# A change to a kernel

A Trainium2 kernel in raw Bass. Each change is traced through the code before it is run; then its result is given, and at the end why.

## The inputs

The reference program's inputs, by name, type and shape:

~~~text
x: float32 [32, 64, 256]
cond_1024: float32 [32, 256]
L0_cond_W_q: float32 [256, 256]
L0_cond_b_q: float32 [256]
L0_cond_W_kv: float32 [256, 512]
L0_cond_b_kv: float32 [512]
L0_cond_no_op_k: float32 [1, 16, 1, 16]
L0_cond_no_op_v: float32 [1, 16, 1, 16]
L0_cond_W_proj: float32 [256, 256]
L0_cond_b_proj: float32 [256]
L0_ffn_router_w: float32 [256, 8]
L0_ffn_router_b: float32 [8]
L0_ffn_w1: float32 [8, 256, 1024]
L0_ffn_b1: float32 [8, 1024]
L0_ffn_w2: float32 [8, 1024, 256]
L0_ffn_b2: float32 [8, 256]
L1_cond_gate_w: float32 [768, 4]
L1_cond_gate_b: float32 [4]
L1_cond_time_w: float32 [256, 8]
L1_cond_time_b: float32 [8]
L1_cond_ew1: float32 [4, 256, 1024]
L1_cond_eb1: float32 [4, 1024]
L1_cond_ew2: float32 [4, 1024, 256]
L1_cond_eb2: float32 [4, 256]
L1_cond_sw1: float32 [256, 1024]
L1_cond_sb1: float32 [1024]
L1_cond_sw2: float32 [1024, 256]
L1_cond_sb2: float32 [256]
L1_ffn_Wr: float32 [256, 8]
L1_ffn_br: float32 [8]
L1_ffn_W1: float32 [8, 256, 1024]
L1_ffn_b1: float32 [8, 1024]
L1_ffn_W2: float32 [8, 1024, 256]
L1_ffn_b2: float32 [8, 256]
L2_cond_Wx: float32 [256, 256]
L2_cond_Wh: float32 [256, 256]
L2_cond_b: float32 [256]
L2_ffn_Wr: float32 [256, 8]
L2_ffn_W1: float32 [8, 256, 1024]
L2_ffn_b1: float32 [8, 1024]
L2_ffn_W2: float32 [8, 1024, 256]
L2_ffn_b2: float32 [8, 256]
L3_cond_w_q: float32 [256, 256]
L3_cond_b_q: float32 [256]
L3_cond_w_k: float32 [256, 256]
L3_cond_b_k: float32 [256]
L3_cond_w_v: float32 [256, 256]
L3_cond_b_v: float32 [256]
L3_cond_w_o: float32 [256, 256]
L3_cond_b_o: float32 [256]
L3_cond_w_f1: float32 [256, 1024]
L3_cond_b_f1: float32 [1024]
L3_cond_w_f2: float32 [1024, 256]
L3_cond_b_f2: float32 [256]
L3_cond_w_ada: float32 [256, 1536]
L3_cond_b_ada: float32 [1536]
L3_ffn_w_gate: float32 [704, 256]
L3_ffn_w_up: float32 [704, 256]
L3_ffn_w_down: float32 [256, 704]
~~~

## The kernel

This version passes the check below. Parts that the changes do not touch are left out, as marked.

~~~python
from contextlib import ExitStack
import numpy as np
import concourse.bass as bass
from concourse import mybir
ALU = mybir.AluOpType
ACT = mybir.ActivationFunctionType
F32 = mybir.dt.float32
BF16 = mybir.dt.bfloat16
I32 = mybir.dt.int32
U32 = mybir.dt.uint32
AX = mybir.AxisListType
P = 128
# ... lines 13 to 32 left out
class Sems:
# ... lines 34 to 38 left out
    def of_pool_dma(self, name):
        return self.kept.enter_context(self.nc.semaphore(name))
# ... lines 41 to 59 left out
def setup_phase(nc, sem, st, x, cond):
    loaded, const0, const1 = sem("setup_loaded"), sem("setup_const0"), sem("setup_const1")
    turned, kept = sem("setup_turned"), sem("setup_kept")
    with nc.sbuf_tensor("cond_rows", [B, D], F32) as cond_rows, \
# ... lines 64 to 115 left out
def l0_cond_phase(nc, sem, st, srcT, dstT, W_q, b_q, W_kv, b_kv, no_op_k, no_op_v, W_proj, b_proj):
    J, G, HH = NB, 4, H // KC
    R = P
    with ExitStack() as mem:
# ... lines 120 to 134 left out
        names = ("rows_in wq_in wkv_in wp_in set0 set1 set2 rows_turned vec_kept wq_turned wqT_kept kv_made diffed dk_made dv_made "
                 "const_made const_kept toward_made toward_kept values_made values_kept scored parted exped summed inverted "
                 "weighed masked out_made out_kept chain").split()
        (rows_in, wq_in, wkv_in, wp_in, set0, set1, set2, rows_turned, vec_kept, wq_turned, wqT_kept, kv_made, diffed, dk_made, dv_made,
         const_made, const_kept, toward_made, toward_kept, values_made, values_kept, scored, parted, exped, summed, inverted,
         weighed, masked, out_made, out_kept, chain) = (sem("l0_" + x) for x in names)
# ... lines 141 to 277 left out
        def _(dve):
            link = Chain(dve, chain)
# ... lines 280 to 326 left out
def dispatch_phase(nc, sem, st, tag, srcT, rows, sums):
# ... lines 328 to 330 left out
    with ExitStack() as mem:
# ... lines 332 to 348 left out
        names = "c0 c1 c2 chain turned kept gates_in mask_in pos_made grouped_made hot_made found_made found_kept rows_made stored".split()
        c0, c1, c2, chain, turned, kept, gates_in, mask_in, pos_made, grouped_made, hot_made, found_made, found_kept, rows_made, stored = (
# ... lines 351 to 413 left out
        def _(dve):
            link = Chain(dve, chain)
# ... lines 416 to 650 left out
class Router:
    def __init__(self, nc, sem, mem, tag, biased):
# ... lines 653 to 662 left out
        self.chain = sem(tag + "_chain")
# ... lines 664 to 709 left out
def l0_router_phase(nc, sem, st, srcT, W, b, w_ada, b_ada, ada_rows):
    with ExitStack() as mem:
# ... lines 712 to 716 left out
        before = sb("before", [P, E8, E8])
# ... lines 718 to 745 left out
        def _(dve):
            link = Chain(dve, r.chain)
# ... lines 748 to 761 left out
def l2_router_phase(nc, sem, st, srcT, W):
# ... lines 763 to 765 left out
    with ExitStack() as mem:
# ... lines 767 to 821 left out
        def _(dve):
            link = Chain(dve, r.chain)
# ... lines 824 to 866 left out
def bias2_phase(nc, sem, st, tag, gates, acc, b2s, accT=None):
    in_, turned, kept = sem(tag + "_in"), sem(tag + "_turned"), sem(tag + "_kept")
    made, moved, added = sem(tag + "_made"), sem(tag + "_moved"), sem(tag + "_added")
    with nc.sbuf_tensor(tag + "_b2", [E8, D], F32) as b2, \
            nc.sbuf_tensor(tag + "_gT", [E8, N], F32) as gT, \
# ... lines 872 to 912 left out
def l1_cond_phase(nc, sem, st, srcT, accT, w1s, w2s, gate_w, gate_b, time_w, time_b, ew1, eb1, ew2, eb2, sw1, sb1, sw2, sb2,
# ... lines 914 to 917 left out
    with ExitStack() as mem:
# ... lines 919 to 933 left out
        above, equal, before = sb("above", [B, E4, E4]), sb("equal", [B, E4, E4]), sb("before", [B, E4, E4])
# ... lines 935 to 946 left out
        names = ("tw_in gate_in b_in const0 const1 silu_done agg_done made shifted exped selected counted listed spread "
                 "columns_set b_turned b_kept shared_hi w1_in w2_in w1_hi w2_hi w1_split w2_split b1_set x_taken x_hi x_ready "
                 "up_done act_done h_ready y_done y_free chain").split()
        (tw_in, gate_in, b_in, const0, const1, silu_done, agg_done, made, shifted, exped, selected, counted, listed, spread,
         columns_set, b_turned, b_kept, shared_hi, w1_in, w2_in, w1_hi, w2_hi, w1_split, w2_split, b1_set, x_taken, x_hi, x_ready,
         up_done, act_done, h_ready, y_done, y_free, chain) = (sem("c1_" + x) for x in names)
# ... lines 953 to 1102 left out
        def _(dve):
            link = Chain(dve, chain)
# ... lines 1105 to 1242 left out
def l1_ffn_phase(nc, sem, st, srcT, accT, w1s, w2s, Wr, br, W1, b1, W2, b2):
# ... lines 1244 to 1248 left out
    with ExitStack() as mem:
# ... lines 1250 to 1271 left out
        names = ("r_in b_in b2_in b_turned b_kept logits_made logits_kept w1_in w2_in w1_hi w2_hi w1_split w2_split x_hi x_ready "
                 "up_done act_done h_ready y_done y_free y_kept gates_set gates_turned gates_kept gates_out mix_used chain").split()
        (r_in, b_in, b2_in, b_turned, b_kept, logits_made, logits_kept, w1_in, w2_in, w1_hi, w2_hi, w1_split, w2_split, x_hi, x_ready,
         up_done, act_done, h_ready, y_done, y_free, y_kept, gates_set, gates_turned, gates_kept, gates_out, mix_used, chain) = (
# ... lines 1276 to 1390 left out
        def _(dve):
            link = Chain(dve, chain)
# ... lines 1393 to 1512 left out
HID = 704
# ... lines 1514 to 1529 left out
GT = GU // P
class QuantWeights:
    def __init__(self, nc, sem, mem, w_gate, w_up, w_down, kept_gu, kept_dn):
        self.w, self.kept_gu, self.kept_dn = (w_gate, w_up, w_down), kept_gu, kept_dn
        self.gu = mem.enter_context(nc.sbuf_tensor("qw_gu", [P, GT, D], F32))
        self.dn = mem.enter_context(nc.sbuf_tensor("qw_dn", [P, KC, HID], F32))
        sb = lambda x, shape: mem.enter_context(nc.sbuf_tensor("qw_" + x, shape, F32))
        self.scale, self.inv, self.m = sb("scale", [P, self.PIECE]), sb("inv", [P, self.PIECE]), sb("m", [P, self.PIECE, QB])
        self.w_in, self.rounded, self.stored, self.chain = (sem(f"qw_{x}") for x in ("w_in", "rounded", "stored", "chain"))
    def load(self, sp):
# ... lines 1540 to 1546 left out
        sp.dma_start(self.dn[:, :, :], w_down.rearrange("(c p) i -> p c i", p=P)).then_inc(w_in, 16)
    PIECE = 22
    def pieces(self, dve):
        link = Chain(dve, self.chain)
        dve.wait_ge(self.w_in, 80)
        gu, dn = (x[:, :, :].rearrange("p j (b q) -> p (j b) q", q=QB) for x in (self.gu, self.dn))
        for i, (blocks, nb) in enumerate(((gu, GT * D // QB), (dn, KC * HID // QB))):
# ... lines 1554 to 1574 left out
    def store(self, sp):
# ... lines 1576 to 1578 left out
        sp.dma_start(self.kept_dn, self.dn[:, :, :].rearrange("p c i -> p (c i)")).then_inc(self.stored, 16)
# ... lines 1580 to 1632 left out
                act.wait_ge(made, s + 1)
                act.activation(h[:, s % 2, :], sums[:, s % 2, 0:KC * C], ACT.Tanh).then_inc(tanhed, 1)
        @block.vector
        def _(dve):
            for s in range(S):
                dve.wait_ge(tanhed, s + 1)
                dve.transpose(dst[:, :, :, s], h[:, s % 2, :].rearrange("p (j c) -> p j c", c=C)).then_inc(kept, 1)
            dve.wait_ge(kept, S)
EPS = 1e-7
MAX_TANH_ARG = float(np.float32(1.0 - 1e-5))
A = float(np.arctanh(MAX_TANH_ARG))
ADA = 6 * D
SH_MSA, SC_MSA, G_MSA, SH_MLP, SC_MLP, G_MLP = (i * D for i in range(6))
HALF = NT // 2
CHUNK = 4
RING = 12
def beta(a, b):
    from math import exp, lgamma
    return exp(lgamma(a) + lgamma(b) - lgamma(a + b))
TO_HEADS = beta(HD / 2, 0.5) / beta(D / 2, 0.5)
def clip_factor(dve, link, n, f, scale=1.0):
    link(dve.tensor_scalar(n, n, EPS, None, ALU.max))
    link(dve.reciprocal(f, n))
    link(dve.scalar_tensor_tensor(out=f, in0=n, scalar=A, in1=f, op0=ALU.min, op1=ALU.mult))
    if scale != 1.0:
        link(dve.tensor_scalar(f, f, scale, None, ALU.mult))
class Modulation:
    def __init__(self, nc, sem, mem):
        sb = lambda name, shape: mem.enter_context(nc.sbuf_tensor("ada_" + name, shape, F32))
        self.w, self.b, self.b1, self.out = sb("w", [P, KC, ADA]), sb("b", [1, ADA]), sb("b1", [1, ADA]), sb("out", [B, ADA])
        self.ps = mem.enter_context(nc.psum_tensor("ada_ps", [P, 3, 512], F32))
        self.w_in, self.b_in, self.raised, self.made, self.kept, self.stored = (
            sem("ada_" + x) for x in "w_in b_in raised made kept stored".split())
    def load(self, sp, w_ada, b_ada):
        sp.dma_start(self.b[:, :], b_ada.unsqueeze(0)).then_inc(self.b_in, 16)
        sp.dma_start(self.w[:, :, :], w_ada.rearrange("(c p) n -> p c n", p=P)).then_inc(self.w_in, 16)
    def raise_scales(self, pool):
        pool.wait_ge(self.b_in, 16)
        for i in range(6):
            at = i * D
            pool.tensor_scalar(self.b1[:, at:at + D], self.b[:, at:at + D], 1.0 if at in (SC_MSA, SC_MLP) else 0.0, None,
                               ALU.add).then_inc(self.raised, 1)
    def products(self, pe, st):
        pe.wait_ge(self.w_in, 16)
        pe.wait_ge(self.raised, 6)
        for i in range(3):
            for k in range(KC):
                pe.matmul(self.ps[0:B, i, :], st.condT[:, k, :], self.w[:, k, i * 512:(i + 1) * 512], start=(k == 0), stop=False)
            pe.matmul(self.ps[0:B, i, :], st.ones[0:1, 0:B], self.b1[:, i * 512:(i + 1) * 512], start=False,
                      stop=True).then_inc(self.made, 1)
    def keep(self, act):
        for i in range(3):
            act.wait_ge(self.made, i + 1)
            act.activation(self.out[:, i * 512:(i + 1) * 512], self.ps[0:B, i, :], ACT.Copy).then_inc(self.kept, 1)
    def store(self, sp, ada_rows):
        sp.wait_ge(self.kept, 3)
        sp.dma_start(ada_rows, self.out[:, :]).then_inc(self.stored, 16)
        sp.wait_ge(self.stored, 16)
def l3_order():
    def attend(t, hi):
        if t + 3 < hi:
            yield "head_scale", t + 3
        if t + 1 < hi:
            yield "score", t + 1
    def attend_turn(t, hi):
        if t + 2 < hi:
            yield "attn_turn", t + 2
    def attend_out(t, lo):
        yield "weigh", t
        if t > lo:
            yield "head_sum", t - 1
    def attend_first(lo):
        for t in range(lo, lo + 3):
            yield "head_scale", t
        yield "attn_turn", lo
        yield "attn_turn", lo + 1
        yield "score", lo
    def narrow(t, parts):
        for p in parts:
            if p == 0:
                yield "qkv_turn", t
            yield "qkv", (t, p)
    def project(ts):
        for t in ts:
            yield "wo_turn", t
            yield "wo", t
    def gated(first):
        for m in range(first, first + HALF):
            yield "gate", m
            if m > first:
                yield "dot", m - 1
        yield "dot", first + HALF - 1
    def moved(ms, stats=True):
        for m in ms:
            yield "move", m
            if stats:
                yield "stats", NT + m
    for n in range(HALF):
        yield "stats", n
    for stage in ("norm_len", "norm_log", "norm_var", "norm_scale"):
        yield stage, 0
    yield "parity", 0
    for n in range(HALF):
        yield "norm", n
        if n in (2, 3):
            yield "qkv_turn", n - 2
    yield "norm_root", 0
    yield "norm_clip", 0
    for t in range(HALF):
        if 2 <= t + 1 < HALF:
            yield "qkv_turn", t + 1
        yield "qkv", (t, 0)
        yield "qkv", (t, 1)
        if t > 0:
            yield "qkv_sum", t - 1
        if t < 2:
            for n in range(4):
                yield "stats", HALF + 4 * t + n
        elif t == 2:
            yield "norm_len", 1
        elif t == 3:
            yield "norm_log", 1
            yield "norm_var", 1
        else:
            if t == 4:
                yield "norm_scale", 1
            yield "norm", HALF + 2 * (t - 4)
            yield "norm", HALF + 2 * (t - 4) + 1
    yield "qkv_sum", HALF - 1
    yield "head_len", 0
    yield "norm_root", 1
    yield "norm_clip", 1
    yield from narrow(HALF, range(3))
    yield "head_fac", 0
    yield from narrow(HALF + 1, range(2))
    yield "qkv_sum", HALF
    yield from narrow(HALF + 1, (2,))
    yield from attend_first(0)
    for t in range(HALF):
        b = t + HALF + 2
        yield from attend(t, HALF)
        if b < NT:
            yield from narrow(b, (0,))
        yield from attend_turn(t, HALF)
        if b < NT:
            yield from narrow(b, (1,))
        yield from attend_out(t, 0)
        if b <= NT:
            yield "qkv_sum", b - 1
        if b < NT:
            yield from narrow(b, (2,))
        if b == NT:
            yield "head_len", 1
        if b == NT + 1:
            yield "head_fac", 1
    yield "head_sum", HALF - 1
    yield "attn_len", 0
    yield from attend_first(HALF)
    yield "attn_fac", 0
    for t in range(HALF, NT):
        i = t - HALF
        yield from attend(t, NT)
        if i == 0:
            for n in range(HALF):
                yield "attn_scale", n
            yield "attn_clip", 0
            yield from project(range(0, 2))
        if i == 1:
# ... lines 1801 to 1912 left out
def l3_cond(nc, sem, st, x, dst, w, ada_rows):
# ... lines 1914 to 1919 left out
    with ExitStack() as mem:
# ... lines 1921 to 1941 left out
        nu2, nu, fu, n2z, nz, xz, th, fy, y2, xy2, a1, a2, dn = (
            sb("m_" + a, [P, NT]) for a in "nu2 nu fu n2z nz xz th fy y2 xy2 a1 a2 dn".split())
        prod = sb("prod", [P, 2, D])
        part = sq_qkv[:, 0:2 * D].rearrange("p (i d) -> p i d", i=2)
        nf2, nf, fac_h = sb("nf2", [P, 2, NT]), sb("nf", [P, NT]), sb("fac_h", [P, NT])
        ps = mem.enter_context(nc.psum_tensor("l3_ps", [P, 8, 512], F32))
        S_BANK, T_BANK, O_BANK = 2, 6, 7
        mod_in, gate_in = ([sem(f"l3_{a}{i}") for i in range(2)] for a in ("mod_in", "gate_in"))
        qkv_in, wo_in, f1_in, f2_in = (sem("l3_" + a) for a in "qkv_in wo_in f1_in f2_in".split())
        chain, squared = sem("l3_chain"), sem("l3_squared")
        stats_done, n2_done, n_rooted, log_in, log_out, var_in, s_rooted, normed, v_done, nv_rooted = (
            sem("l3_" + a) for a in "stats_done n2_done n_rooted log_in log_out var_in s_rooted normed v_done nv_rooted".split())
        q_turned, q_kept, q_made, q_out, q_sq, q_summed, h_tot, nh_rooted, n3_rooted, h_done = (
            sem("l3_" + a) for a in "q_turned q_kept q_made q_out q_sq q_summed h_tot nh_rooted n3_rooted h_done".split())
        c0, a_turned, k_kept, q_masked, v_kept, scored, exped, weighed, o_kept, o_sq, o_summed, o_len, oh_rooted, o_tot, no_rooted, a_done = (
            sem("l3_" + a) for a in ("c0 a_turned k_kept q_masked v_kept scored exped weighed o_kept o_sq o_summed o_len oh_rooted "
                                     "o_tot no_rooted a_done").split())
        wo_turned, wo_kept, wo_made, u_done, nu_rooted = (sem("l3_" + a) for a in "wo_turned wo_kept wo_made u_done nu_rooted".split())
        z_done, dots, nz_rooted, thin, tanhed, weights_done, parted, moved = (
            sem("l3_" + a) for a in "z_done dots nz_rooted thin tanhed weights_done parted moved".split())
        f_turned, f_kept, f_made, hid_done, nf_in, nf_rooted = (
            sem("l3_" + a) for a in "f_turned f_kept f_made hid_done nf_in nf_rooted".split())
        g_turned, g_kept, g_made, y_done = (sem("l3_" + a) for a in "g_turned g_kept g_made y_done".split())
        class Squares:
            def __init__(self):
                self.n, self.of = 0, {}
            def __call__(self, act, src, out, key):
                if self.n >= 2:
                    act.wait_ge(squared, self.n - 1)
                act.activation(trash[:, self.n % 2, 0:src.shape[1]], src, ACT.Square, accum_out=out).then_inc(squared, 1)
                self.n += 1
                self.of[key] = self.n
        counted = {}
        n_squares = 0
        for stage, i in l3_order():
            if stage in ("norm", "wo", "gate", "f1") or stage == "f2" and i[1] == 1:
                n_squares += 1
                counted[stage, i] = n_squares
        block = mem.enter_context(nc.Block())
        @block.sync
        def _(sp):
            def rows(out, c, at, sem_in):
                for a in range(2):
                    first = (c % 4) * CHUNK
                    width = out.shape[2]
                    src = ada_rows.rearrange("(t a) n -> a t n", a=2)[a, first:first + CHUNK, at:at + width]
                    sp.dma_start(out[a * S:(a + 1) * S, :, :], src.partition_broadcast(S)).then_inc(sem_in, 16)
            def modulation(c):
                if c >= 2:
                    sp.wait_ge(v_done, CHUNK * (c - 1))
                rows(mod[:, c % 2, :, :], c, SH_MSA if c < 4 else SH_MLP, mod_in[c % 2])
            def gate(c):
                if c >= 2:
                    sp.wait_ge(z_done, CHUNK * (c - 1))
                rows(gates[:, c % 2, :, :], c, G_MSA if c < 4 else G_MLP, gate_in[c % 2])
            def weight(out, W, sem_in):
                sp.dma_start(out, W.rearrange("(c p) n -> p c n", p=P)).then_inc(sem_in, 16)
            def bias(out, b, sem_in):
                sp.dma_start(out, b.partition_broadcast(P)).then_inc(sem_in, 16)
            modulation(0)
            modulation(1)
            for i, name in enumerate("qkv"):
                weight(w_qkv[:, :, i * D:(i + 1) * D], w["w_" + name], qkv_in)
                bias(b_qkv[:, i * D:(i + 1) * D], w["b_" + name], qkv_in)
            modulation(2)
            modulation(3)
            weight(w_o[:, :, :], w["w_o"], wo_in)
            bias(b_o[:, :], w["b_o"], wo_in)
            gate(0)
            gate(1)
            weight(w_f1[:, :, :], w["w_f1"], f1_in)
            bias(b_f1[:, :], w["b_f1"], f1_in)
            weight(w_f2[:, :, :], w["w_f2"], f2_in)
            bias(b_f2[:, :], w["b_f2"], f2_in)
            modulation(4)
            modulation(5)
            gate(2)
            gate(3)
            modulation(6)
            modulation(7)
            for c_ in range(4, 8):
                gate(c_)
        @block.gpsimd
        def _(pool):
            pool.iota(parity[:, 0:1], pattern=[[0, 1]], base=0, channel_multiplier=1,
                      allow_small_or_imprecise_dtypes=True).then_inc(c0, 1)
            pool.memset(v1[:, :, :, HD], 1.0).then_inc(c0, 1)
        @block.tensor
        def _(pe):
            def qkv_turn(t):
                pe.wait_ge(v_done, t + 1)
                if t >= 2:
                    pe.wait_ge(q_kept, t - 1 if t < HALF else t)
                for k in range(KC):
                    last = pe.transpose(ps[:, qkv_turn_bank(t), k * P:(k + 1) * P], v[:, t, k * P:(k + 1) * P], st.ident[:, :])
                last.then_inc(q_turned, 1)
            def qkv_part(tp):
                t, p = tp
                a, z = QKV_PARTS(t)[p]
                pe.wait_ge(q_kept, t + 1)
                if t == 0 and p == 0:
                    pe.wait_ge(qkv_in, 96)
                if 2 <= t < HALF:
                    pe.wait_ge(q_out, qkv_before(t - 2) + p + 1)
                if t >= HALF and (t, p) != (HALF, 0):
                    pe.wait_ge(q_out, qkv_before(t) + p)
                for k in range(KC):
                    last = pe.matmul(ps[:, qkv_bank(t, p), 0:z - a], qkv_T[:, t % 2, k, :], w_qkv[:, k, a:z],
                                     start=(k == 0), stop=(k == KC - 1))
                last.then_inc(q_made, 1)
            def attn_turn(t):
                pe.wait_ge(h_done, t + 1)
                if t >= 1:
                    pe.wait_ge(k_kept, t)
                    pe.wait_ge(q_masked, KC * t)
                for i in range(2 * KC):
                    last = pe.transpose(ps[:, T_BANK, i * P:(i + 1) * P], qkv[:, t % RING, i * P:(i + 1) * P], st.ident[:, :])
                last.then_inc(a_turned, 1)
            def score(t):
                pe.wait_ge(k_kept, t + 1)
                pe.wait_ge(q_masked, KC * (t + 1))
                if t >= 1:
                    pe.wait_ge(exped, t)
                for a in range(2):
                    for c_ in range(KC):
                        for g in range(4):
                            rows = slice(32 * g, 32 * g + 32)
                            last = pe.matmul(
                                ps[a * S:(a + 1) * S, S_BANK + g, c_ * P:(c_ + 1) * P].rearrange("p (j q) -> p j q", j=2),
                                kT[rows, t % 2, c_, a * S:(a + 1) * S], qT[rows, t % 2, c_, :, a * S:(a + 1) * S],
                                start=(c_ == 0), stop=True, skip_group_check=True)
                last.then_inc(scored, 1)
            def weigh(t):
                pe.wait_ge(exped, t + 1)
                pe.wait_ge(v_kept, t + 1)
                if t >= 1:
                    pe.wait_ge(o_kept, t)
                for h in range(H):
                    c_, g, j = h // 8, (h % 8) // 2, h % 2
                    for a in range(2):
                        rows = slice(a * S, (a + 1) * S)
                        last = pe.matmul(ps[rows, O_BANK, h * (HD + 1):(h + 1) * (HD + 1)], e[rows, t % 2, g, c_, j, :],
                                         v1[rows, t % 3, h, :], start=(h == 0), stop=True, skip_group_check=True)
                last.then_inc(weighed, 1)
            def wo_turn(t):
                pe.wait_ge(a_done, t + 1)
                if t == 0:
                    pe.wait_ge(q_kept, NT)
                else:
                    pe.wait_ge(wo_kept, t)
                for k in range(KC):
                    last = pe.transpose(ps[:, 0, k * P:(k + 1) * P], v[:, t, k * P:(k + 1) * P], st.ident[:, :])
                last.then_inc(wo_turned, 1)
            def wo(t):
                pe.wait_ge(wo_kept, t + 1)
                if t == 0:
                    pe.wait_ge(wo_in, 32)
                    pe.wait_ge(q_out, qkv_before(NT))
                else:
                    pe.wait_ge(u_done, t)
                for k in range(KC):
                    last = pe.matmul(ps[:, 1, 0:D], wo_T[:, t % 2, k, :], w_o[:, k, :], start=(k == 0), stop=(k == KC - 1))
                last.then_inc(wo_made, 1)
            def f1_turn(t):
                pe.wait_ge(v_done, NT + t + 1)
                if t == 0:
                    pe.wait_ge(k_kept, NT)
                    pe.wait_ge(q_masked, KC * NT)
                elif t == 1:
                    pe.wait_ge(o_kept, NT)
# ... lines 2112 to 2155 left out
            stages = dict(qkv_turn=qkv_turn, qkv=qkv_part, attn_turn=attn_turn, score=score, weigh=weigh, wo_turn=wo_turn, wo=wo,
# ... lines 2157 to 2161 left out
        def _(act):
# ... lines 2163 to 2222 left out
            def wo_turn(t):
# ... lines 2224 to 2236 left out
            def tanh(h):
# ... lines 2238 to 2240 left out
                act.activation(half(th, h), half(nz, h), ACT.Tanh).then_inc(tanhed, 1)
# ... lines 2242 to 2271 left out
            stages = dict(norm_len=norm_len, norm_log=norm_log, norm_var=norm_var, norm=norm, norm_root=norm_root, qkv_turn=qkv_turn,
                          qkv=qkv_part, head_len=head_len, attn_turn=attn_turn, score=score, weigh=weigh, attn_len=attn_len,
                          attn_fac=attn_fac, wo_turn=wo_turn, wo=wo, gate_len=gate_len, gate=gate, tanh=tanh, move=move,
# ... lines 2275 to 2279 left out
        def _(dve):
            link = Chain(dve, chain)
# ... lines 2282 to 2294 left out
            def norm_log(h):
                dve.wait_ge(n_rooted, h + 1)
                link(dve.tensor_scalar(half(n, h), half(n, h), EPS, None, ALU.max))
# ... lines 2298 to 2350 left out
            def head_fac(h):
# ... lines 2352 to 2357 left out
                link(dve.tensor_scalar(half(nh, h), half(nh, h), EPS, None, ALU.max))
                link(dve.reciprocal(half(fh, h), half(nh, h)))
                link(dve.scalar_tensor_tensor(out=half(fh, h), in0=half(nh, h), scalar=A, in1=half(fh, h), op0=ALU.min, op1=ALU.mult))
# ... lines 2361 to 2392 left out
            def attn_fac(h):
                dve.wait_ge(oh_rooted, h + 1)
                link(dve.tensor_scalar(half(oh, h), half(oh, h), EPS, None, ALU.max))
                link(dve.reciprocal(half(fo, h), half(oh, h)))
                link(dve.scalar_tensor_tensor(out=half(fo, h), in0=half(oh, h), scalar=A, in1=half(fo, h), op0=ALU.min, op1=ALU.mult))
# ... lines 2398 to 2431 left out
            def tanh(h):
                dve.wait_ge(nz_rooted, h + 1)
                dve.tensor_scalar(half(nz, h), half(nz, h), EPS, None, ALU.max).then_inc(thin, 1)
            def gate_fac(h):
# ... lines 2436 to 2440 left out
                link(dve.tensor_tensor(q(fy), q(fy), q(th), ALU.mult))
# ... lines 2442 to 2446 left out
                link(dve.tensor_tensor(q(dn), q(n2x), q(y2), ALU.mult))
                link(dve.tensor_tensor(q(dn), q(dn), q(xy2), ALU.add))
                link(dve.tensor_scalar(q(dn), q(dn), EPS, None, ALU.max))
                link(dve.reciprocal(q(dn), q(dn)))
                link(dve.tensor_scalar(q(a2), q(n2x), -1.0, 1.0, ALU.mult, ALU.add))
                link(dve.tensor_tensor(q(a2), q(a2), q(fy), ALU.mult))
                link(dve.tensor_tensor(q(a2), q(a2), q(dn), ALU.mult))
                dve.tensor_tensor(q(a1), q(a1), q(dn), ALU.mult).then_inc(weights_done, 1)
# ... lines 2455 to 2493 left out
QB = 16
def l3_ffn_phases(nc, sem, st, src, res, out, kept_gu, kept_dn):
# ... lines 2496 to 2500 left out
    with ExitStack() as mem:
        sb = lambda name, shape: mem.enter_context(nc.sbuf_tensor("f_" + name, shape, F32))
        gu, dn = sb("gu", [P, GT, D]), sb("dn", [P, KC, HID])
# ... lines 2504 to 2515 left out
        names = ("gu_in dn_in w_turned w_kept x_quanted x_turned x_kept gu_made silu_kept up_kept hid_made h_quanted "
                 "h_turned h_kept y_made y_kept y_done chain").split()
        (gu_in, dn_in, w_turned, w_kept, x_quanted, x_turned, x_kept, gu_made, silu_kept, up_kept, hid_made, h_quanted,
         h_turned, h_kept, y_made, y_kept, y_done, chain) = (sem("f_" + x) for x in names)
        stored = [sem(f"f_stored{i}") for i in range(2)]
        groups = [("gu", c, list(range(j, min(j + 4, GT)))) for c in range(KC) for j in range(0, GT, 4)]
        groups += [("dn", c, list(range(j, min(j + 4, HC)))) for c in range(KC) for j in range(0, HC, 4)]
# ... lines 2523 to 2526 left out
        def _(sp):
            sp.dma_start(gu[:, :, :].rearrange("p j k -> p (j k)"), kept_gu).then_inc(gu_in, 16)
            sp.dma_start(dn[:, :, :].rearrange("p c i -> p (c i)"), kept_dn).then_inc(dn_in, 16)
# ... lines 2530 to 2535 left out
        def _(pe):
            def turn_weights():
                for n, (what, c, js) in enumerate(groups):
# ... lines 2539 to 2541 left out
                    for i, j in enumerate(js):
                        if what == "gu":
                            last = pe.transpose(w_bank(n)[:, i, :], gu[:, j, c * P:(c + 1) * P], st.ident[:, :])
                        else:
                            last = pe.transpose(w_bank(n)[0:rows_of(j), i, :], dn[:, c, j * P:j * P + rows_of(j)], st.ident[:, :])
# ... lines 2547 to 2644 left out
        def _(dve):
            link = Chain(dve, chain)
# ... lines 2647 to 2738 left out
~~~

## The check

Each version is built for the chip and then run in the instruction-level simulator with its race detector on. The run must end, and the outputs must be finite and agree with the reference within bounds. A version can fail by a data race, a semaphore race, a deadlock, NaN or inf, wrong values, a read of memory that it has not written, or a refusal by the build. The simulator fills memory that was never written with NaN and refuses most reads of bytes that still belong to an earlier tile.

## Change 1, to the kernel above

~~~diff
--- before.py
+++ after.py
@@ -2026,6 +2026,8 @@
             pool.iota(parity[:, 0:1], pattern=[[0, 1]], base=0, channel_multiplier=1,
                       allow_small_or_imprecise_dtypes=True).then_inc(c0, 1)
             pool.memset(v1[:, :, :, HD], 1.0).then_inc(c0, 1)
+            pool.tensor_tensor(dn[:, 0:8], th[:, 0:8], th[:, 8:16], ALU.mult).then_inc(chain, 1)
+            pool.tensor_scalar(dn[:, 8:16], th[:, 0:8], EPS, A, ALU.max, ALU.mult).then_inc(chain, 1)
         @block.tensor
         def _(pe):
             def qkv_turn(t):
~~~

### Trace

1. The diff has one hunk, in the `@block.gpsimd` function of `l3_cond`. It adds two Pool instructions after the `v1` memset. The first is a `tensor_tensor` that reads `th[:, 0:8]` and `th[:, 8:16]` and writes `dn[:, 0:8]`. The second is a `tensor_scalar` that reads `th[:, 0:8]` and writes `dn[:, 8:16]`. Each increments `chain` by 1. No wait is added.

2. Names and shapes. `th` and `dn` come from `sb("m_" + a, [P, NT]) for a in "nu2 nu fu n2z nz xz th fy y2 xy2 a1 a2 dn"`, so both are SBUF tensors of [128, NT]. The constant `NT` lies in a left-out part. `modulation` uses chunks c from 0 to 7 with `CHUNK = 4`; `(c % 4) * CHUNK` covers 16 tiles, and c >= 4 starts the MLP half. That gives NT = 16 and HALF = 8, which fits `t + HALF + 2`. Slices 0:8 and 8:16 are in bounds. `EPS` and `A` are module floats.

3. Legality. Pool may read and write SBUF; no PSUM operand appears. The operands are fp32, all starting at partition 0, with matching [128, 8] shapes. The call form `tensor_scalar(out, in, s1, s2, op0, op1)` matches `dve.tensor_scalar(q(a2), q(n2x), -1.0, 1.0, ALU.mult, ALU.add)`. `pool.tensor_scalar` is already used in `raise_scales`. No refusal follows from the operands.

4. Who writes `th` before the Pool reads it? The printed writer is on ScalarE: `act.activation(half(th, h), half(nz, h), ACT.Tanh).then_inc(tanhed, 1)`. It runs in stage `tanh`, after `dve.wait_ge(nz_rooted, h + 1)` and the `thin` increment, which lies deep in the gate part of the schedule: after qkv, attention and wo. The Pool block holds only an iota and a memset, neither with a wait, so the new read is reached at the start of the phase. At that time no value has been put into `th` by this phase. `th` is a fresh `sbuf_tensor`, and its bytes are either never written, hence NaN, or leftovers of an earlier phase's tensor.

5. Is there any order between that read and the ACT write? The Pool waits on nothing, and its new instructions increment only `chain`. The printed ACT stage does not wait on `chain`, and its `thin` comes from a DVE instruction. If DVE's `Chain` waits on `chain`, that could couple them by accident, but only by count, as the next step shows. So the access pair on `th` may also count as a race, and likewise `dn` against `link(dve.tensor_tensor(q(dn), q(n2x), q(y2), ALU.mult))`.

6. Semaphore `chain`. `link = Chain(dve, chain)` on the vector engine owns `l3_chain`; the class body is left out. The name and uses such as `link(dve.reciprocal(f, n))` indicate that each linked DVE instruction increments it and waits for its own count. With two foreign increments, a wait for value 1 can be met by the Pool's `tensor_tensor` before the DVE instruction ends. At the first link the semaphore may hold 0, 1 or 2 from Pool. So different increments can meet one wait: a semaphore race. It is met when DVE reaches its first linked wait, by a stage such as `norm_log` with `link(dve.tensor_scalar(half(n, h), ...))`, which comes after `n_rooted`.

7. Timing of the three faults. The Pool read of `th` comes at once after a tiny iota and a memset. The DVE's first `chain` wait comes later, behind statistics. The conflicting `th` and `dn` writes come much later still. Does the read stop the run? The Trainium skill does not say, but the check refuses a read of memory that was never written. If an earlier phase's tensor covered those bytes, they would hold finite old data and the read would not be refused as unwritten; the space taken by large earlier phases makes that possible, though the check's words also refuse bytes belonging to an earlier tile.

8. Neighbours on Pool. The two new instructions share inputs and write disjoint columns of `dn`, and neither touches `parity` or `v1`. The `dn` values are overwritten on DVE before use in `reciprocal(q(dn), q(dn))`, so no wrong value is expected to survive.

9. Weighing. The read of `th` before any write in the phase is all but certain, since Pool waits on nothing, and is the earliest event. The foreign increments on `chain` are a second fault, independent of timing, met at DVE's first linked wait. The unordered `th` and `dn` pairs come last. The forecast is a failure, first by the read of `th` with no data in it, with the semaphore race on `chain` as the main rival.

Verdict before the run: it reads memory that it has not written, or goes out of bounds (chance of passing: 2 in 100).

### Result

The version read memory that it had not written, or went out of bounds.

~~~text
RuntimeError: Attempt to read data for sbuf tensor l3_m_th (id: 282) accessed memory that's potentially conflicting with
  - m1_gT (line 1250, 
~~~

## Trying a fix

Step 4 found it: the message, cut after line 1250, names `l3_m_th` (id 282) still holding `m1_gT` bytes. Pool must wait for the last `weights_done`, when `th` and `dn` are free; increments belong on `c0`, since step 6's `chain` fault may remain otherwise.

~~~diff
--- before.py
+++ after.py
@@ -2027,6 +2027,8 @@
                       allow_small_or_imprecise_dtypes=True).then_inc(c0, 1)
             pool.memset(v1[:, :, :, HD], 1.0).then_inc(c0, 1)
-            pool.tensor_tensor(dn[:, 0:8], th[:, 0:8], th[:, 8:16], ALU.mult).then_inc(chain, 1)
-            pool.tensor_scalar(dn[:, 8:16], th[:, 0:8], EPS, A, ALU.max, ALU.mult).then_inc(chain, 1)
+            pool.wait_ge(weights_done, sum(stage == "gate_fac" for stage, _ in l3_order()))
+            pool.tensor_tensor(dn[:, 0:8], th[:, 0:8], th[:, 8:16], ALU.mult).then_inc(c0, 1)
+            pool.tensor_scalar(dn[:, 8:16], th[:, 0:8], EPS, A, ALU.max, ALU.mult).then_inc(c0, 1)
+            pool.wait_ge(c0, 4)
         @block.tensor
         def _(pe):
~~~

The last `weights_done` follows every `tanh` write and the last printed use of `dn`, so both halves of `th` hold data. `chain` is left to DVE. The new `c0` increments likely come after all early waits on it, and the wait for 4 ends Pool's work before the buffers are released. The risk is that `gate_fac` is not the schedule's stage name or that a left-out line uses `dn` later; both seem unlikely. Chance of passing: 83 in 100.

The patched version passed the check.

The run confirms that, on `c0` behind the wait, both Pool instructions are accepted in the simulator; it was not run on a chip. The patch cures the fault but gives up the early start. Against the refusal, the read needs only `th` written; the wait for the last `weights_done` also serves the write of `dn`. That `chain` would still fault, and that `gate_fac` counts those increments, were guesses at left-out lines; `chain` was not tested alone.

## Why change 1 failed

The rule comes from the check: most reads of bytes that still belong to an earlier tile are refused. For such reads the bytes of a fresh SBUF tensor therefore have to be written first, and each read has to be ordered after that write. Before the change the Pool block read neither `th` nor `dn`; it only wrote `parity` and `v1`.

On a chip the read would return stale bytes. The two increments on `chain`, which DVE's `Chain` also uses, could harm a run if its left-out body waits on counts; that body is not printed, so harm on a chip is not settled.

The trace in hindsight. Step 4 decided it, and the message settles the doubt of step 7: the bytes belonged to an earlier tensor, and the read was refused for that rather than as unwritten memory. Step 2 inferred NT = 16 from chunk counts; the arithmetic holds, though `NT` itself is not printed. Step 6, and step 9 where it calls the `chain` fault independent of timing, rested on the left-out body of `Chain`; no run tested that fault or step 5's races on `th` and `dn` alone. The patched version keeps both Pool instructions, places them behind `weights_done` and moves their increments to `c0`.

To carry over. When an added instruction reads a tensor, find the writes of the bytes it reads since the tensor was allocated, and what orders the new read after them; a freshly allocated SBUF tensor can still hold an earlier phase's bytes.
